# A change to a kernel

A Trainium2 kernel in Tile. Each change is traced through the code before it is run; then its result is given, and at the end why.

## The kernel

This version passes the check below.

~~~python
from contextlib import ExitStack
import concourse.bass as bass
import concourse.tile as tile
from concourse import mybir
from concourse._compat import with_exitstack
F32 = mybir.dt.float32
AF = mybir.ActivationFunctionType
ALU = mybir.AluOpType
PSUM = bass.MemoryType.PSUM
P = 128
HALF = 512
STEPS = 5
EPS = 1e-5
SQ = 32
NSQ = P // SQ
W3A, W3B, W4A, W4B, W5A, W5B, U3, U5, WG = range(9)
B3, B4, B5, BU3, BU5 = range(5)
R11, R21, R22, T1, T2, T3, T4 = range(7)
S1, S2, S4 = range(3)
LIGHT, ANY, BLOCK = range(3)
PLACES = (2, 3, 5, 6, 7)
UNITS = ((0, 0), (1, 1), (0, 1), (1, 0))
@with_exitstack
def tile_two_gnn_layers(
    ctx: ExitStack,
    tc: tile.TileContext,
    x: bass.AP,
    adjT: bass.AP,
    weights: bass.AP,
    biases: bass.AP,
    gbias: bass.AP,
    out: bass.AP,
):
    nc = tc.nc
    pin = tc.keep_in_program_order
    B, N, D = x.shape
    NC = N // P
    NH = N // HALF
    CH = HALF // P
    lo, hi = bass.ts(0, HALF), bass.ts(1, HALF)
    const = ctx.enter_context(tc.tile_pool(name="const", bufs=1))
    pre = ctx.enter_context(tc.tile_pool(name="pre", bufs=4))
    nat = ctx.enter_context(tc.tile_pool(name="nat", bufs=4))
    flip = ctx.enter_context(tc.tile_pool(name="flip", bufs=2))
    sums = ctx.enter_context(tc.tile_pool(name="sums", bufs=3))
    tr = ctx.enter_context(tc.tile_pool(name="tr", bufs=6))
    agg = ctx.enter_context(tc.tile_pool(name="agg", bufs=4))
    work = ctx.enter_context(tc.tile_pool(name="work", bufs=4))
    small = ctx.enter_context(tc.tile_pool(name="small", bufs=2))
    dram = ctx.enter_context(tc.tile_pool(name="dram", bufs=1, space=bass.MemoryType.DRAM))
    ps_m = ctx.enter_context(tc.tile_pool(name="ps_m", bufs=3, space=PSUM))
    ps_g = ctx.enter_context(tc.tile_pool(name="ps_g", bufs=5, space=PSUM))
    def dma(out, in_):
        pin(nc.sync.dma_start(out=out, in_=in_))
    def load_x(b):
        xt = pre.tile([P, NC, D], F32, tag="xt", name=f"xt_{b}")
        dma(xt, x[b].rearrange("(p c) d -> p c d", c=NC))
        return xt
    xts = {b: load_x(b) for b in range(2)}
    adj_op = const.tile([P, 7, CH, HALF], F32, tag="adj", name="adj_op")
    r12 = [agg.tile([P, 2, HALF], F32, tag="mT", name=f"r12_{i}") for i in range(2)]
    for slot, kh in ((R11, 0), (R21, 1)):
        dma(adj_op[:, slot], adjT[:, bass.ts(kh, CH), 0:HALF])
    for i in range(2):
        dma(r12[i], adjT[:, bass.ts(i, 2), HALF:N])
    dma(adj_op[:, R22], adjT[:, bass.ts(1, CH), HALF:N])
    for b in range(2, 4):
        xts[b] = load_x(b)
    gb = const.tile([P, D], F32, tag="gb", name="gb")
    dma(gb, gbias.to_broadcast([P, D]))
    w_sb = const.tile([P, 9, D], F32, tag="w", name="w_sb")
    dma(w_sb, weights)
    b_sb = const.tile([P, 5], F32, tag="b", name="b_sb")
    dma(b_sb, biases)
    mhalf = const.tile([P, NC], F32, tag="mhalf", name="mhalf")
    pin(nc.gpsimd.memset(mhalf, -0.5))
    def adj_sums(slots):
        for c in slots:
            pin(nc.vector.tensor_sub(adj_op[:, T1, c], r12[c // 2][:, c % 2], adj_op[:, R11, c]))
            pin(nc.vector.tensor_sub(adj_op[:, T2, c], adj_op[:, R22, c], adj_op[:, T1, c]))
            pin(nc.vector.tensor_sub(adj_op[:, T3, c], adj_op[:, R22, c], r12[c // 2][:, c % 2]))
            pin(nc.vector.tensor_sub(adj_op[:, T4, c], adj_op[:, R21, c], adj_op[:, T2, c]))
    bsum = const.tile([P, 3], F32, tag="bsum", name="bsum")
    def weight_sums():
        for wa, wb in ((W3A, W3B), (W4A, W4B), (W5A, W5B)):
            pin(nc.vector.tensor_add(w_sb[:, wa, :], w_sb[:, wa, :], w_sb[:, wb, :]))
        pin(nc.vector.tensor_sub(w_sb[:, W3A, :], w_sb[:, W3A, :], w_sb[:, W4A, :]))
        for i, (ba, bb) in enumerate(((B3, BU3), (B4, BU3), (B5, BU5))):
            pin(nc.vector.tensor_add(bsum[:, i : i + 1], b_sb[:, ba : ba + 1], b_sb[:, bb : bb + 1]))
    def normalize(dst, src, nm, then):
        stats, mv, ve, rstd, nmr = {}, {}, {}, {}, {}
        def statistics(i, cs):
            if i not in stats:
                stats[i] = small.tile([P, NC, 6], F32, tag="stats", name=f"stats_{nm}{i}")
            for c in cs:
                pin(nc.vector.bn_stats(stats[i][:, c, :], src[i][:, c, :]))
        def scales(i):
            mv[i] = small.tile([P, NC, 2], F32, tag="mv", name=f"mv_{nm}{i}")
            for c in range(NC):
                pin(nc.vector.bn_aggr(mv[i][:, c, :], stats[i][:, c, :]))
            ve[i] = small.tile([P, NC], F32, tag="ve", name=f"ve_{nm}{i}")
            pin(nc.vector.tensor_scalar_add(ve[i], mv[i][:, :, 1], EPS))
            rstd[i] = small.tile([P, NC], F32, tag="rstd", name=f"rstd_{nm}{i}")
            pin(nc.gpsimd.tensor_tensor(rstd[i], ve[i], mhalf, ALU.pow))
        def shift(i):
            nmr[i] = small.tile([P, NC], F32, tag="nmr", name=f"nmr_{nm}{i}")
            pin(
                nc.vector.scalar_tensor_tensor(
                    nmr[i], mv[i][:, :, 0], -1.0, rstd[i], ALU.mult, ALU.mult
                )
            )
        def relu(i):
            for c in range(NC):
                pin(
                    nc.scalar.activation(
                        dst[i][:, :, c],
                        src[i][:, c, :],
                        AF.Relu,
                        bias=nmr[i][:, c : c + 1],
                        scale=rstd[i][:, c : c + 1],
                    )
                )
        first, second = range(CH), range(CH, NC)
        yield ANY
        statistics(0, range(NC))
        yield ANY
        scales(0)
        statistics(1, first)
        yield ANY
        shift(0)
        statistics(1, second)
        scales(1)
        relu(0)
        then(0)
        yield ANY
        shift(1)
        relu(1)
        then(1)
    def pair_sums(hN, nm):
        s = sums.tile([P, 3, D, CH], F32, tag="s", name=f"s_{nm}")
        (l11, l12), (l21, l22) = [(h[:, :, 0:CH], h[:, :, CH:NC]) for h in hN]
        pin(nc.vector.tensor_add(s[:, S1], l21, l22))
        pin(nc.vector.tensor_sub(s[:, S2], s[:, S1], l11))
        def others():
            pin(nc.vector.tensor_sub(l21, l11, l21))
            pin(nc.vector.tensor_sub(s[:, S4], l12, s[:, S2]))
        return s, others
    def product(bank, left, right, start=True):
        for c in range(CH):
            pin(
                nc.tensor.matmul(
                    bank,
                    left[:, :, c],
                    right[c],
                    start=start and c == 0,
                    stop=c == CH - 1,
                    skip_group_check=True,
                )
            )
    def operand(slot):
        return [adj_op[:, slot, c] for c in range(CH)]
    def quadrants(hN):
        return [(h[:, :, 0:CH], h[:, :, CH:NC]) for h in hN]
    def transposed_pair(nm):
        return [agg.tile([P, N], F32, tag="mT", name=f"mT_{nm}_{i}") for i in range(2)]
    def aggregate(hN, s, nm, place):
        def bank(k):
            return ps_m.tile([P, HALF], F32, tag="pm", name=f"pm{k}_{nm}")
        def kept(k, src):
            t = agg.tile([P, HALF], F32, tag=f"k{k}", name=f"{k}_{nm}", bufs=1)
            pin(nc.scalar.copy(t, src))
            return t
        (l11, l12), (s3, l22) = quadrants(hN)
        mT = transposed_pair(nm)
        a = bank("a")
        product(a, l11, operand(R11))
        p1 = kept("p1", a)
        place(1)
        b = bank("b")
        product(b, l12, operand(R21))
        pin(nc.vector.tensor_add(mT[0][:, lo], b, p1))
        place(2)
        product(a, s[:, S2], operand(T2), start=False)
        u2 = kept("u2", a)
        place(3)
        c = bank("c")
        product(c, s[:, S1], operand(T1))
        p5 = kept("p5", c)
        place(4)
        product(a, s3, operand(T3), start=False)
        pin(nc.vector.tensor_add(mT[1][:, hi], a, p5))
        place(5)
        product(c, s[:, S4], operand(R22), start=False)
        pin(nc.vector.tensor_add(mT[0][:, hi], c, u2))
        place(6)
        product(a, l22, operand(T4), start=False)
        pin(nc.scalar.copy(mT[1][:, lo], a))
        place(7)
        return mT
    def aggregate_plainly(hN, nm, place):
        (l11, l12), (l21, l22) = quadrants(hN)
        mT = transposed_pair(nm)
        r12_op = [r12[c // 2][:, c % 2] for c in range(CH)]
        k = 0
        for cols, upper, lower in ((lo, operand(R11), operand(R21)), (hi, r12_op, operand(R22))):
            banks = [ps_g.tile([P, HALF], F32, tag="pg", name=f"pq_{nm}_{i}_{k}") for i in range(2)]
            for right, lefts in ((upper, (l11, l21)), (lower, (l12, l22))):
                for i in range(2):
                    product(banks[i], lefts[i], right, start=right is upper)
                    if right is lower:
                        pin(nc.scalar.copy(mT[i][:, cols], banks[i]))
                    k += 1
                    place(k)
        return mT
    def scratch_for(kind, nm):
        scratch = dram.tile([P, N], F32, tag=f"{kind}_{nm}", name=f"{kind}_{nm}")
        return scratch, scratch.rearrange("(a y) (k f) -> k y a f", a=NSQ, k=NSQ)
    def by_blocks(hN, k):
        return hN[bass.ts(k, SQ)].rearrange("y (a e) j -> y a (e j)", e=SQ)
    def natural_tile(nm, tag="hN"):
        return nat.tile([P, D, NC], F32, tag=tag, name=f"{tag}_{nm}")
    def natural_from(hT, nm):
        stored = []
        for i in range(2):
            sq = flip.tile([P, NSQ, SQ, NC], F32, tag="sq", name=f"sq_{nm}_{i}")
            for nh in range(NH):
                js = bass.ts(nh, CH)
                pin(
                    nc.vector.transpose(
                        sq[:, :, :, js].rearrange("p k e j -> p j k e"),
                        hT[i][:, bass.ts(nh, HALF)].rearrange("p (j k e) -> p j k e", j=CH, k=NSQ),
                    )
                )
            scratch, blocks = scratch_for("fn", f"{nm}_{i}")
            dma(scratch, sq.rearrange("p k e j -> p (k e j)"))
            stored.append(blocks)
        hN = []
        for i in range(2):
            h = natural_tile(f"{nm}_{i}")
            for k in range(NSQ):
                dma(by_blocks(h, k), stored[i][k])
            hN.append(h)
        return hN
    def transposed_from(scratch, nm):
        sq = flip.tile([P, NSQ, SQ, NC], F32, tag="sq", name=f"sqt_{nm}")
        dma(sq.rearrange("p k e j -> p (k e j)"), scratch)
        hT = tr.tile([P, N], F32, tag="hT", name=f"hT_{nm}")
        def squares():
            for nh in range(NH):
                js = bass.ts(nh, CH)
                pin(
                    nc.vector.transpose(
                        hT[:, bass.ts(nh, HALF)].rearrange("p (j k e) -> p j k e", j=CH, k=NSQ),
                        sq[:, :, :, js].rearrange("p k e j -> p j k e"),
                    )
                )
        return hT, squares
    parked = {}
    x1s = {}
    def prelude(pair, kept=None):
        both = (2 * pair, 2 * pair + 1)
        first = pair == 0
        for b in both:
            if b not in xts:
                xts[b] = load_x(b)
        xt = [xts.pop(b) for b in both]
        yield LIGHT
        h0 = [natural_tile(f"a{b}", "hP") for b in both]
        def add_bias(i):
            for c in range(NC):
                pin(nc.gpsimd.tensor_add(xt[i][:, c, :], xt[i][:, c, :], gb))
        yield from normalize(h0, xt, f"a{pair}", add_bias)
        if not first:
            yield ANY
            s, others = pair_sums(h0, f"a{pair}")
            yield ANY
            others()
        yield BLOCK
        if first:
            aT = aggregate_plainly(h0, f"a{pair}", place)
        else:
            aT = aggregate(h0, s, f"a{pair}", place if kept is not None else lambda k: None)
        for units in (UNITS[:2], UNITS[2:]):
            yield ANY
            for i, g in units:
                pt = ps_g.tile([P, CH, D], F32, tag="pg", name=f"po_{both[i]}_{g}")
                for j in range(CH):
                    pin(
                        nc.tensor.matmul(
                            pt[:, j, :],
                            aT[i][:, bass.ts(g * CH + j, P)],
                            w_sb[:, WG, :],
                            start=True,
                            stop=True,
                        )
                    )
                half = xt[i][:, bass.ts(g, CH), :]
                pin(nc.vector.tensor_add(half, pt, half))
        for i, b in enumerate(both):
            x1s[b] = dram.tile([P, NC, D], F32, tag=f"x1d_{b}", name=f"x1d_{b}")
        hN = [natural_tile(f"b{b}", "hP") for b in both]
        parked[pair] = []
        def park(i):
            scratch, blocks = scratch_for("ft", f"{both[i]}")
            for k in range(NSQ):
                dma(blocks[k], by_blocks(hN[i], k))
            dma(x1s[both[i]], xt[i])
            parked[pair].append((scratch, blocks))
        yield from normalize(hN, xt, f"b{pair}", park)
        if kept is not None:
            kept[pair] = hN
    background = {"gen": None, "kind": None}
    todo = []
    def proceed():
        background["kind"] = next(background["gen"], None)
    def preludes(first):
        for pair in range(first, B // 2):
            yield from prelude(pair)
    fixed = {}
    def place(k):
        if k in fixed:
            for piece in fixed.pop(k):
                piece()
        elif k in (5, 6) and todo:
            todo.pop(0)()
        elif background["kind"] == LIGHT or (background["kind"] == ANY and k in PLACES):
            proceed()
    def put(k, piece):
        fixed.setdefault(k, []).append(piece)
    def gates(mT, hT, nm):
        def view(t, u):
            return t[u[0]][:, bass.ts(u[1], HALF)]
        def add(bank, w, moving, start, stop):
            pin(
                nc.tensor.matmul(
                    bank, w_sb[:, w, :], moving, start=start, stop=stop, skip_group_check=True
                )
            )
        banks, rh, z = {}, {}, {}
        for u in UNITS:
            tag = f"{nm}_{u[0]}{u[1]}"
            pg = ps_g.tile([P, HALF], F32, tag="pg", name=f"pr_{tag}")
            add(pg, W4A, view(mT, u), True, False)
            add(pg, U3, view(hT, u), False, True)
            r = work.tile([P, HALF], F32, tag="r", name=f"r_{tag}")
            pin(nc.scalar.activation(r, pg, AF.Sigmoid, bias=bsum[:, 1:2]))
            pin(nc.vector.tensor_mul(r, r, view(hT, u)))
            banks[u], rh[u] = pg, r
        for u in UNITS:
            add(banks[u], W3A, view(mT, u), False, True)
            t = work.tile([P, HALF], F32, tag="z", name=f"z_{nm}_{u[0]}{u[1]}")
            pin(nc.scalar.activation(t, banks[u], AF.Sigmoid, bias=bsum[:, 0:1]))
            z[u] = t
        for u in UNITS:
            tag = f"{nm}_{u[0]}{u[1]}"
            pg = ps_g.tile([P, HALF], F32, tag="pg", name=f"pv_{tag}")
            add(pg, W5A, view(mT, u), True, False)
            add(pg, U5, rh[u], False, True)
            hv = work.tile([P, HALF], F32, tag="hv", name=f"hv_{tag}", bufs=3)
            pin(nc.scalar.activation(hv, pg, AF.Tanh, bias=bsum[:, 2:3]))
            h = view(hT, u)
            pin(nc.vector.tensor_sub(hv, hv, h))
            pin(nc.vector.tensor_mul(hv, hv, z[u]))
            pin(nc.vector.tensor_add(h, h, hv))
    pairs = B // 2
    kept = {}
    one, two = prelude(0, kept), prelude(1, kept)
    def run(gen, n):
        for _ in range(n):
            next(gen, None)
    def later(gen, n=1):
        return lambda: run(gen, n)
    state = {}
    def sums_of(i):
        st = state[i]
        st["s"], others = pair_sums(st["hN"], st["nm"])
        others()
    def begin(i, pair, hN):
        state[i] = {"pair": pair, "step": 0, "hN": hN, "nm": f"b{pair}"}
    def transposes(i, pair):
        both = [transposed_from(parked[pair][k][0], f"{2 * pair + k}") for k in range(2)]
        state[i]["next hT"] = [hT for hT, _ in both]
        return [squares for _, squares in both]
    def start_first():
        begin(0, 0, kept[0])
        sums_of(0)
        for k, piece in enumerate(transposes(0, 0)):
            put(3 + k, piece)
    def start_second():
        begin(1, 1, kept[1])
        sums_of(1)
    run(one, 6)
    put(1, lambda: adj_sums(range(0, 2)))
    put(2, lambda: adj_sums(range(2, 4)))
    put(4, later(two, 3))
    put(5, later(two, 2))
    put(6, later(two, 1))
    put(8, later(two, 2))
    run(one, 1)
    put(1, later(one, 3))
    put(2, later(one, 1))
    put(3, later(one, 1))
    put(5, later(one, 1))
    put(7, start_first)
    run(two, 1)
    weight_sums()
    def step(i):
        st = state[i]
        pair, n = st["pair"], st["step"]
        nm = f"{pair}_{n}"
        if n == 0:
            hT = st["hT"] = st.pop("next hT")
        last = n == STEPS - 1
        follower = pair + 2
        if last and follower < pairs:
            for k, piece in enumerate(transposes(i, follower)):
                put(2 + k, piece)
            new = [natural_tile(f"{follower}_{k}", "hP") for k in range(2)]
            for k in range(2):
                for q in range(NSQ):
                    dma(by_blocks(new[k], q), parked[follower][k][1][q])
        hT = st["hT"]
        mT = aggregate(st["hN"], st["s"], nm, place)
        gates(mT, hT, nm)
        hN = natural_from(hT, nm)
        st["step"] += 1
        st["hN"], st["nm"] = hN, nm
        if not last:
            put(7, lambda: sums_of(i))
            return
        for k in range(2):
            todo.append(output(2 * pair + k, hN[k]))
        if follower < pairs:
            nxt = st["next hT"]
            begin(i, follower, new)
            state[i]["next hT"] = nxt
            put(7, lambda: sums_of(i))
        else:
            st["pair"] = None
    def output(b, h):
        x1 = pre.tile([P, NC, D], F32, tag="xt", name=f"x1_{b}")
        dma(x1, x1s[b])
        def piece():
            view = x1.rearrange("p j d -> p d j")
            pin(nc.vector.tensor_add(view, view, h))
            dma(out[b].rearrange("(p c) d -> p c d", c=NC), x1)
        return piece
    def between():
        if background["kind"] == BLOCK:
            proceed()
    put(1, later(two, 3))
    put(2, later(two, 1))
    put(5, later(two, 1))
    put(6, later(two, 1))
    put(7, start_second)
    step(0)
    for k, piece in enumerate(transposes(1, 1)):
        put(2 + k, piece)
    background["gen"] = preludes(2)
    proceed()
    step(1)
    while any(st["pair"] is not None for st in state.values()):
        for i in range(2):
            if state[i]["pair"] is not None:
                between()
                step(i)
    for piece in todo:
        piece()
def kernel(**inputs):
    import numpy as np
    import concourse.bacc as bacc
    from concourse.bass_utils import run_bass_kernel_spmd
    def at(name):
        return np.asarray(inputs[name])
    B, N, D = at("x").shape
    nch = N // P
    adj = at("adj").reshape(P, nch, P, nch)
    mats = []
    for name in ("L1_gnn_w3_w", "L1_gnn_w4_w", "L1_gnn_w5_w"):
        w = at(name)
        mats += [w[:, :D].T, w[:, D:].T]
    mats += [at("L1_gnn_u3_w").T, at("L1_gnn_u5_w").T, at("L0_gnn_weight")]
    cols = [at(f"L1_gnn_{n}_b") for n in ("w3", "w4", "w5", "u3", "u5")]
    laid = {
        "x": at("x"),
        "adjT": adj.transpose(2, 3, 1, 0).reshape(P, nch, N),
        "weights": np.stack(mats, axis=1),
        "biases": np.stack(cols, axis=1),
        "gbias": at("L0_gnn_bias").reshape(1, D),
    }
    nc = bacc.Bacc("TRN2", target_bir_lowering=False, num_devices=1)
    arrays, args = {}, []
    for name, a in laid.items():
        a = np.ascontiguousarray(a)
        arrays[f"in_{name}_dram"] = a
        args.append(nc.dram_tensor(f"in_{name}_dram", a.shape, mybir.dt.from_np(a.dtype), kind="ExternalInput").ap())
    args.append(nc.dram_tensor("out_0_dram", (B, N, D), F32, kind="ExternalOutput").ap())
    with tile.TileContext(nc) as tc:
        tile_two_gnn_layers(tc, *args)
    r = run_bass_kernel_spmd(nc, [arrays], core_ids=[0])
    return r.results[0]["out_0_dram"]
~~~

## The check

Each version is built for the chip and then run in the instruction-level simulator with its race detector on. The run must end, and the outputs must be finite and agree with the reference within bounds. A version can fail by a data race, a semaphore race, a deadlock, NaN or inf, wrong values, a read of memory that it has not written, or a refusal by the build. The simulator fills memory that was never written with NaN and refuses most reads of bytes that still belong to an earlier tile. Tile gives a tile its slot at its first write; tiles of one tag take their slots in the order in which the code first writes them, while other ready work may be reordered; a deadlock over slots is found when the kernel is built. The race detector takes semaphore waits and drains, with what follows from them, as order. Queue order serves between TensorE's matmuls and transposes, except in the row-tile case below; on another engine it does not order a compute instruction's write after an earlier compute instruction's read, whatever the distance. It also counts as data races, when nothing orders them, two engines on one PSUM bank and 32-partition quadrant, reads included; two matmuls from different row tiles of one tiling mode into one bank and quadrant; and two Pool instructions in which different Q7 cores both read or both write the same 16 partitions, the cores being counted from each operand's start partition. A wait on an engine's compute instruction covers its earlier compute instructions. Most reads of SBUF or PSUM bytes last written under another tensor's name are refused, padding included.

## Change 1, to the kernel above

~~~diff
--- before.py
+++ after.py
@@ -17,7 +17,7 @@
 B3, B4, B5, BU3, BU5 = range(5)
 R11, R21, R22, T1, T2, T3, T4 = range(7)
 S1, S2, S4 = range(3)
-LIGHT, ANY, BLOCK = range(3)
+LIGHT, ANY, BLOCK, HOLD = range(4)
 PLACES = (2, 3, 5, 6, 7)
 UNITS = ((0, 0), (1, 1), (0, 1), (1, 0))
 @with_exitstack
@@ -257,6 +257,7 @@
         return hT, squares
     parked = {}
     x1s = {}
+    begun = set()
     def prelude(pair, kept=None):
         both = (2 * pair, 2 * pair + 1)
         first = pair == 0
@@ -265,6 +266,8 @@
                 xts[b] = load_x(b)
         xt = [xts.pop(b) for b in both]
         yield LIGHT
+        while pair % 2 == 0 and pair > 2 and pair - 2 not in begun:
+            yield HOLD
         h0 = [natural_tile(f"a{b}", "hP") for b in both]
         def add_bias(i):
             for c in range(NC):
@@ -318,12 +321,14 @@
             yield from prelude(pair)
     fixed = {}
     def place(k):
-        if k in fixed:
-            for piece in fixed.pop(k):
-                piece()
-        elif k in (5, 6) and todo:
+        taken = k in fixed or (k in (5, 6) and todo)
+        if k in (5, 6) and todo:
             todo.pop(0)()
-        elif background["kind"] == LIGHT or (background["kind"] == ANY and k in PLACES):
+        for piece in fixed.pop(k, ()):
+            piece()
+        if taken:
+            return
+        if background["kind"] == LIGHT or (background["kind"] == ANY and k in PLACES):
             proceed()
     def put(k, piece):
         fixed.setdefault(k, []).append(piece)
@@ -414,13 +419,16 @@
         follower = pair + 2
         if last and follower < pairs:
             for k, piece in enumerate(transposes(i, follower)):
-                put(2 + k, piece)
+                put(6 + k, piece)
             new = [natural_tile(f"{follower}_{k}", "hP") for k in range(2)]
             for k in range(2):
                 for q in range(NSQ):
                     dma(by_blocks(new[k], q), parked[follower][k][1][q])
         hT = st["hT"]
         mT = aggregate(st["hN"], st["s"], nm, place)
+        begun.add(pair)
+        if background["kind"] == HOLD:
+            proceed()
         gates(mT, hT, nm)
         hN = natural_from(hT, nm)
         st["step"] += 1
~~~

### Trace

1. The hunks in order.
   - Constants: `HOLD` is added as a fourth yield kind.
   - `begun = set()` is new Python state with no tile.
   - `prelude`: after `yield LIGHT`, even pairs above 2 yield `HOLD` until `pair - 2` is in `begun`. This delays the first writes of tag `hP` (pool `nat`, 4 slots).
   - `place`: a `todo` piece and the fixed pieces may now both run at one k, `todo` first.
   - `step`: the follower's `squares` move from places 2, 3 to 6, 7. They read tag `sq` (2 slots) and write tag `hT` (6 slots).
   - `step`: after `aggregate`, `begun.add(pair)` runs, with one `proceed()` if the kind is `HOLD`.

2. `HOLD` mechanics. Can the background stick? `place` proceeds only on `LIGHT` or `ANY`, and `between` only on `BLOCK`, so `HOLD` advances only by the new line after `aggregate`. Until the condition is met, each such call yields `HOLD` again. `begun.add(pair)` stands before that `proceed()`, so the first step of pair 2 opens the gate for pair 4. Re-entry into a running generator is excluded: the preludes from pair 2 on have `kept` None, so their `aggregate` gets `lambda k: None`.

3. Pace of the background. After LIGHT, a later prelude has six ANY pieces (A1–A6), one BLOCK, then six more (A7–A12). The piece A12 ends the prelude and starts the next, up to its LIGHT. Steps alternate between the states; call them index 0, 1, 2 and so on, each state's last step being 8 and 9. Place 7 normally holds `sums_of`, leaving 2, 3, 5, 6 for ANY.
   - Index 1: place 1 takes LIGHT; 2 and 3 hold transposes; 5 and 6 take A1, A2.
   - Index 2: A3–A6, reaching BLOCK. Index 3: `between` aggregates, then A7–A10.
   - Index 4: A11, A12 (pair 2 parked), LIGHT of pair 3 at place 4, then A1, A2.
   - Index 5: A3–A6. Index 6: BLOCK, A7–A10. Index 7: A11, A12 (pair 3 parked), and pair 4, if the batch has one, loads `xt`.

   `parked[2]` is needed at index 8 and `parked[3]` at index 9. Both exist.

4. Does the hold make `parked[4]` late? At index 7, place 4, LIGHT turns into HOLD. The calls after the aggregates of 7, 8 and 9 yield HOLD again, since `begun` is {0, 1}. At index 10 pair 2 is added and the generator reaches A1.
   - Index 11: A1–A4. Index 12: A5, A6, BLOCK. Index 13: aggregate, A7–A10.
   - Index 14: A11, A12 (pair 4 parked), LIGHT of pair 5, which is odd and not held, A1, A2.
   - Index 15: A3–A6. Index 16: BLOCK, A7–A10. Index 17: A11, A12 (pair 5 parked), then HOLD for pair 6.

   Needs are index 18 and 19, so both are met, and the state at 17 equals that at 7: the pattern repeats. The batch size is not in the printed lines; with four pairs the hold never fires, and with more it has this period.

5. Slots of `hP`. At index 8 `new` for pair 2 takes two; at index 9 `new` for pair 3 takes two. Each pair is released by the aggregate of its first step, index 10 or 11. Could a prelude `relu` want a fifth slot while all four are held? With the hold, pair 4's first `hP` write is A3 at index 11, place 5. The pair 2 tiles were last read by products of index 10, issued earlier, so two slots come free without waiting on anything behind that `relu`. Its `hN` tiles come at index 14, when the pair 3 tiles (index 11) are done and `h0` was consumed at index 13. For pair 5 the four slots serve `h0` and then `hN` likewise; at index 18 the DMAs into `new` need only finished tiles. No cycle is found.

6. Slots of `sq`. In a last step `transposes` issues DMAs into two `sqt` tiles, filling both slots. They stay held to places 6 and 7 instead of 2 and 3. Does anything want `sq` in between? `natural_from` is the only other user and comes after `aggregate` and `gates`. Prelude parking uses `hP` and DRAM only. The `sqt` tiles wait for the previous step's stores, which are already on the queue. Closed by `hN = natural_from(hT, nm)` standing after the aggregate.

7. Slots of `hT`. Pairs 0 and 1 hold four; at index 8 pair 2's two make six. At index 9, places 6 and 7, pair 3's tiles need the slots of pair 0, whose last readers are the gates, their in-place updates and the transposes of index 8, all earlier in program order. The new tiles are first read by `gates` at index 10 or 11. `st["next hT"]` is set when `transposes` is called, carried through `nxt`, and popped at n == 0. All `squares` have run by then, since place 7 precedes the end of the aggregate.

8. `place` with shared keys. At index 8, place 6 runs the first `squares`; place 7 runs `sums_of(1)` and then the second. At index 9, place 5 runs the first output; place 6 the second output, then `squares`; place 7 `sums_of(0)`, then `squares`. Does popping a list while a piece adds to `fixed` lose work? `start_first` puts at 3 and 4 from place 7, and `fixed.pop(k, ())` has taken its list already. Place 8 of `aggregate_plainly` works too: `taken` is true and the list is run. When `fixed` is empty and `todo` is empty, `taken` is falsy and the old background rule applies.

9. `todo` and `xt` slots (pool `pre`, 4). The held prelude keeps pair 4's two `xt` tiles from index 7. The outputs of index 8 take the other two and leave at index 9, places 5 and 6. Those of index 9 reuse them and leave at index 10. `load_x` for pair 5 comes at index 14, after `park` of pair 4 stored its `xt`. At no point are six needed. The stores stand on the sync queue ahead of the loads that wait for their slots, so the wait has an earlier cause.

10. Vector order in a last step. Moving `squares` behind `tensor_add(mT[0][:, hi], c, u2)` makes VectorE wait later for the `sqt` load, which depends only on earlier parking and stores. At index 9 `sums_of(0)` waits for the `new` DMAs of index 8. Those DMAs depend on parked scratch written by index 4. None depends on work behind it. The transposes keep the same operands, 4-byte SBUF tiles, and touch no PSUM bank. Tile generates the semaphores from the accesses, so the moved instructions keep their waits.

11. Space, shapes and values. No tile, tag or buffer count changes. The arithmetic is the same pieces, each run once: `h0` is still written before `pair_sums`, and `new` before `sums_of`. A last step with no follower puts no `squares`, and the closing loop still drains `todo`.

12. Weighing. The riskiest access is the held prelude's first `hP` write at index 11, against the `new` tiles of pairs 2 and 3. It closes with `begun.add(pair)` after the aggregate that frees two slots. The second risk, a missing `parked[4]`, closes with the count of step 4. No fault was found, so the forecast is a pass; the remaining doubt is in slot timing that the builder decides.

Verdict before the run: it passes the check (chance of passing: 89 in 100).

### Result

The version passed the check. It also gave the right result on a Trainium2 chip.

## Why change 1 passed

A near version deadlocked:

~~~text
DeadlockException: Deadlock detected!
Tile hP_a9_2379 (needed by I-2604, InstActivation from kernel.py::115) is waiting for a slot of tag 'hP' of pool 'nat' (bufs=4); all of that tag's slots are held by hP_2_1_2196, hP_3_0_2355, hP_3_1_2356, hP_a8_2378.
If the tiles on a line above must be live at the same time, raise bufs= for their tag or give some of them another tag.
  line 507, in kernel: with tile.TileContext(nc) as tc:
~~~

From that version to this one:

~~~diff
--- before.py
+++ after.py
@@ -258,4 +258,5 @@
     parked = {}
     x1s = {}
+    begun = set()
     def prelude(pair, kept=None):
         both = (2 * pair, 2 * pair + 1)
@@ -266,4 +267,6 @@
         xt = [xts.pop(b) for b in both]
         yield LIGHT
+        while pair % 2 == 0 and pair > 2 and pair - 2 not in begun:
+            yield HOLD
         h0 = [natural_tile(f"a{b}", "hP") for b in both]
         def add_bias(i):
@@ -314,10 +317,6 @@
     def proceed():
         background["kind"] = next(background["gen"], None)
-    loaded = set()
     def preludes(first):
         for pair in range(first, B // 2):
-            before = pair - 1 - pair % 2
-            while before >= first and before not in loaded:
-                yield HOLD
             yield from prelude(pair)
     fixed = {}
@@ -426,9 +425,9 @@
                 for q in range(NSQ):
                     dma(by_blocks(new[k], q), parked[follower][k][1][q])
-            loaded.add(follower)
-            if background["kind"] == HOLD:
-                proceed()
         hT = st["hT"]
         mT = aggregate(st["hN"], st["s"], nm, place)
+        begun.add(pair)
+        if background["kind"] == HOLD:
+            proceed()
         gates(mT, hT, nm)
         hN = natural_from(hT, nm)
~~~

The tightest place is tag `hP` of pool `nat`, four slots. After the last steps of pairs 0 and 1 all four hold the `new` tiles of pairs 2 and 3. Pair 4's `relu` writes need two back.

The near version opened the gate at `loaded.add(follower)`, before an aggregate. Counted through the places, pair 4's `relu(0)` and `relu(1)` then fall at places 2 and 3 of pair 2's first aggregate. By place 2 the products of `l11` and `l12` are issued, so `hP_2_0` can go and `hP_a8` takes its slot. `hP_2_1` is still needed by `product(a, l22, operand(T4), start=False)`, after place 6. That product waits for the add into `mT[1][:, hi]`, which reads `p5`. `p5` is a ScalarE copy pinned behind the `hP_a9` activation, which waits for `hP_2_1`: a cycle. The message names exactly these holders and an activation; the path through `p5` is read from the code.

Here `begun.add(pair)` follows `mT = aggregate(...)`. The first `proceed()` after the gate only reaches an ANY yield, and pair 4's activations fall at places 5 and 6 of pair 3's first step, behind every reader of pair 2's tiles. The rule is from message and code: a pinned write must not wait for a slot whose last reader depends on work pinned behind it.

The trace in hindsight. The forecast was right. Step 5 decided it: the held prelude's first `hP` writes at index 11 find pair 2's two slots freed by products of index 10. Recounting the six pieces on each side of BLOCK gives the same places as steps 3 and 4. One clause of step 6 is too narrow: `park` also stores the `xt` tiles through `dma(x1s[both[i]], xt[i])`, so parking does not use `hP` and DRAM only. It still does not touch `sq`, so the conclusion of that step stands. 

Step 4 rested on a left-out batch size. The near version's `hP_a9` shows at least ten batch entries, so pair 4 exists and the hold does fire in this run; whether pair 6 exists is still not shown. The pass settles the slot-timing doubt of step 12 for this build. The trace did not work out what an earlier opening would do; the near version shows it.

To carry over. When a change moves the point at which background work may claim slots of a full tag, find the last reader of each held tile. Check that the first pinned write to a new tile does not wait for a slot whose last reader depends on work pinned behind that write.
